# A change to a kernel

A Trainium2 kernel in raw Bass. Each change is traced through the code before it is run; then its result is given, and at the end why.

## The inputs

From the reference program:

~~~python
kernel_name = 'mk_cond_seq_d2_seqx_r2_1871d7'
~~~

The reference program's inputs, by name, type and shape:

~~~text
x: float32 [8, 512, 576]
cond_1152: float32 [8, 576]
L0_cond_W_qkv: float32 [576, 1728]
L0_cond_b_qkv: float32 [1728]
L0_cond_W_proj: float32 [576, 576]
L0_cond_b_proj: float32 [576]
L0_cond_W_fc1: float32 [576, 2304]
L0_cond_b_fc1: float32 [2304]
L0_cond_W_fc2: float32 [2304, 576]
L0_cond_b_fc2: float32 [576]
L0_cond_W_ada: float32 [576, 3456]
L0_cond_b_ada: float32 [3456]
L1_cond_P: float32 [576, 64]
L1_cond_W: float32 [2016, 576]
L1_cond_b: float32 [2016]
~~~

## The kernel

This version passes the check below. Parts that the changes do not touch are left out, as marked.

~~~python
import concourse.bass as bass
import numpy as np
from concourse import mybir
from contextlib import ExitStack
BATCH, TOKENS, C = 8, 512, 576
HEADS = 16
HD = C // HEADS
FF = 4 * C
RANK = 64
PAR = 128
KT = 4
REM = C - KT * PAR
HALF = C // 2
TT = TOKENS // PAR
# ... lines 15 to 20 left out
W_PARTS, A_PARTS = 2 * KT + 1, 2 * KT + 2
# ... lines 22 to 25 left out
FULL_PASSES = [(_w, _a, PAR) for _w, _a, _ in PASSES]
QK_COLS = 2 * C
QK_TILES = QK_COLS // PAR
RING = 4
# ... lines 30 to 39 left out
    return out
MOVES = {(s, p): 0 for s in range(RING) for p in range(2)}
MOVES_AFTER = []
for _t in range(QK_TILES):
    for _h, _k, _r, _n, _p in pieces(_t):
        MOVES[_h % RING, _t % 2] += 3
    MOVES_AFTER.append(dict(MOVES))
def last_tile(h):
# ... lines 48 to 75 stand in the diff
    if unit[0] in ("el", "rv"):
        return 0
    early = {"ln": True, "v": unit[1] == 0, "qk": unit[1] < EARLY_QK}[unit[0]]
    return 1 if early else 0
PBUF = [_n % 3 for _n in range(SLOTS - 4)] + [0, 1, 2, 1]
PBUF_BEFORE = [next(_n - _d for _d in range(1, SLOTS) if PBUF[(_n - _d) % SLOTS] == PBUF[_n]) for _n in range(SLOTS)]
def is_there(b, n):
    return not isinstance(b, int) or 0 <= b * SLOTS + n < BATCH * SLOTS
PARTS_AT = {n: [] for n in range(SLOTS)}
ENDS_AT = {n: [] for n in range(-2, SLOTS)}
POS, _uses = {}, 0
for _n, _u in FIRST_SLOT:
    _two = _u[0] in ("v", "qk", "p")
    _last = _n + (_two and _u not in IN_ONE_SLOT)
    for _part in range(2 if _two else 1):
        PARTS_AT[min(_n + _part, _last)].append((_u, _part))
    ENDS_AT[_last].append(_u)
# ... lines 93 to 96 left out
for _it in range(-1, BATCH + 1):
    for _n, _u in FIRST_SLOT:
# ... lines 99 to 101 left out
G_SHIFT = G_TABLE[1, FIRST_SLOT[0][1]] - G_ALL
assert G_ALL % 2 == 0 and G_SHIFT % 2 == 0
for _it in range(0, BATCH - 1):
    for _n, _u in FIRST_SLOT:
        if (_it, _u) in G_TABLE and (_it > 0 or shift(_u) > 0):
            assert G_TABLE[_it, _u] == _it * G_ALL + G_SHIFT + POS[_u]
def g_use(it, unit):
    return G_TABLE[it, unit] if isinstance(it, int) else it * G_ALL + (G_SHIFT + POS[unit])
def g_bank(it, unit):
    return (G_TABLE[it, unit] if isinstance(it, int) else POS[unit]) % 2
def build(nc, x, cond_t, w_ada, b_ada, w_qk, b_qk, w_v, b_v, w_proj, b_proj, w_fc1, b_fc1, w_fc2,
# ... lines 113 to 116 left out
    def sem(name):
        return every.enter_context(nc.semaphore(name))
# ... lines 119 to 123 left out
        engine.nop(nofuse=True)
    with every:
        PB = [every.enter_context(nc.psum_tensor(f"bank{i}", [PAR, 512], fp32)) for i in range(8)]
        ident = sb(every, "ident", [PAR, PAR])
        adaT = sb(every, "adaT", [PAR, 4, KT + 1, BATCH])
# ... lines 129 to 178 left out
        STAGES = [(src, dst, n, t) for src, dst, n in SPLITS for t in range(KT + 1)]
        PROJ = 2 * (KT + 1)
        xb = x.rearrange("b (t p) c -> b p t c", p=PAR)
        def load_x(engine, b, tt):
            engine.dma_start(xln[:, tt, :].unsqueeze(1), xb[bass.ds(b, 1), :, tt, :].rearrange("o p c -> p o c")).then_inc(x_in[tt], 16)
# ... lines 184 to 190 left out
        def invert(pool, b, part):
# ... lines 192 to 195 left out
            pool.tensor_scalar(rstd[:, 0, first:end], mv[:, first:end, 1], LN_EPS, None, ALU.add).then_inc(rstd_step, 1)
            pool.wait_ge(rstd_step, done + 1)
            pool.tensor_tensor(rstd[:, 1, first:end], rstd[:, 0, first:end], mhalf[:, first:end], ALU.pow).then_inc(rstd_step, 1)
        def normalise(dve, b, tt):
            dve.wait_ge(rstd_step, 4 * b + (4 if tt == TT - 1 else 2))
            dve.tensor_scalar(xln[:, tt, :], xln[:, tt, :], mv[:, tt, 0:1], rstd[:, 1, tt:tt + 1],
                              ALU.subtract, ALU.mult).then_inc(ln_norm, 1)
        with nc.Block() as block:
            @block.sync
            def _(sp):
# ... lines 206 to 222 left out
            def _(pool):
# ... lines 224 to 236 left out
                for i, (src, dst, n, t) in enumerate(STAGES):
# ... lines 238 to 243 left out
                    if i == 2:
                        for part in INVERT_AT.values():
                            invert(pool, 0, part)
            @block.scalar
            def _(act):
                act.wait_ge(cond_in, 16)
                act.activation(siluT[:, :, :], cond[:, :, :], ACT.Silu).then_inc(silu_done, 1)
                for i, (src, dst, n, t) in enumerate(STAGES):
                    rows = PAR if t < KT else REM
                    act.wait_ge(stage_in[i % 3], 16 * (i // 3 + 1))
                    act.activation(dst[0:rows, t if t < KT else 2 * KT, :], stage[i % 3][0:rows, 0:n], ACT.Copy).then_inc(hi_done, 1)
                act.wait_ge(hi_done, len(STAGES))
                act.activation(wlast[0:REM, :], f32(wp[0:REM, 2 * KT, :]), ACT.Copy).then_inc(wlast_done, 1)
            @block.vector
            def _(dve):
# ... lines 259 to 263 left out
                for t in range(KT + 1):
                    dve.tensor_scalar(bvb[:, t, :], bvb[:, t, :], bv[:, t:t + 1], None, ALU.mult).then_inc(bvb_done, 1)
# ... lines 266 to 273 left out
                def split_lo(i):
                    src, dst, n, t = STAGES[i]
                    dve.wait_ge(hi_done, i + 1)
                    if t < KT:
                        dve.tensor_tensor(dst[:, KT + t, :], stage[i % 3][:, 0:n], f32(dst[:, t, :]), ALU.subtract).then_inc(lo_done, 1)
                    else:
                        dve.tensor_tensor(dst[REM:PAR, 2 * KT, :], stage[i % 3][0:REM, 0:n], f32(dst[0:REM, 2 * KT, :]), ALU.subtract).then_inc(lo_done, 1)
                dve.wait_ge(bada_in, 16)
                for i, (c0, n) in enumerate(ADA_CHUNKS):
                    dve.wait_ge(ada_mm, i + 1)
                    dve.tensor_tensor(ada[:, c0:c0 + n], PB[i % 2][0:BATCH, 0:n], bada[:, c0:c0 + n], ALU.add).then_inc(ada_rows, 1)
# ... lines 285 to 290 left out
                for j in range(4):
                    for rows, f0, f1 in ((PAR, 0, KT), (REM, KT, KT + 1)):
                        dve.tensor_scalar(adaT[0:rows, j, f0:f1, :],
                                          PB[4][0:rows, 40 * j + 8 * f0:40 * j + 8 * f1].rearrange("p (f b) -> p f b", b=BATCH),
                                          float(j % 2), None, ALU.add).then_inc(adaT_done, 1)
# ... lines 296 to 298 left out
                for half in range(2):
                    dve.tensor_tensor(beff[:, half * HALF:(half + 1) * HALF], PB[2 + half][:, 0:HALF],
                                      bproj[:, half * HALF:(half + 1) * HALF], ALU.add).then_inc(beff_done, 1)
# ... lines 302 to 308 left out
            def _(pe):
# ... lines 310 to 342 left out
        hT = sb(acts, "hT", [PAR, A_PARTS, TOKENS], fp32r)
        vv = sb(acts, "vv", [PAR, TT, HEADS, 2 * HD + 1], fp32r)
# ... lines 345 to 363 left out
        pick = sb(acts, "pick", [PAR, HEADS])
        lower = sb(acts, "lower", [RANK, HEADS])
        scaled = carry[0:RANK, BLOCKS * BATCH:BLOCKS * BATCH + 2 * RANK]
        wrot = sb(acts, "wrot", [PAR, KT + 1, PAR])
        small = sb(acts, "small", [RANK, 7])
        minus1, inv, less1, twice, shifted, placed, factor = (small[:, i:i + 1] for i in range(7))
        G, M, S, O = PB[0:2], PB[2:4], PB[4:6], PB[6]
# ... lines 371 to 377 stand in the diff
        moved = {(s, p): sem(f"moved{s}{p}") for s in range(RING) for p in range(2)}
        m_full, m_read, mT, mrow_done = sem("m_full"), sem("m_read"), sem("mT"), sem("mrow_done")
        mrow_in = [sem("mrow_in0"), sem("mrow_in1")]
        s_full, exp_f, exp_hi, p_lo, pv = sem("s_full"), sem("exp_f"), sem("exp_hi"), sem("p_lo"), sem("pv")
        ot_done, oT, recip_done, o_read, o_norm = sem("ot_done"), sem("oT"), sem("recip_done"), sem("o_read"), sem("o_norm")
        early_moved = sem("early_moved")
        ax_full, ax_free = sem("ax_full"), sem("ax_free")
# ... lines 385 to 395 left out
        def run_phases(engine, slot, between=None):
# ... lines 397 to 401 left out
        def pivot_matrix(phase, h):
            return lu[h % 2] if phase else chol[h % 2]
        def has_next(b):
            return not isinstance(b, int) or 0 <= b < BATCH - 1
        def units(b, named):
            return [u for u in named if not isinstance(b, int) or (b, u) in G_TABLE]
        def v_use(b, half, tt):
            return g_use(b - shift(("v", half, tt)), ("v", half, tt))
        with nc.Block() as block:
            @block.sync
            def _(sp):
                for key in MOVES:
                    sp.sem_inc(moved[key], 16)
                sp.wait_ge(fixed, CONSTANTS)
                def load_wrot(b, i):
                    cols = bass.ds((RV * b + i) * PAR, PAR)
                    sp.dma_start(wrot[:, 0:KT, :], w_rot[0:KT * PAR, cols].rearrange("(k p) n -> p k n", p=PAR)).then_inc(wrot_in, 16)
# ... lines 419 to 425 stand in the diff
                            load_wrot(b + (i + 1) // RV, (i + 1) % RV)
                    for _, t in [u for u in units(b, ENDS_AT[n]) if u[0] == "qk"]:
                        bt = b + shift(("qk", t))
                        sp.wait_ge(g_free, g_use(b, ("qk", t)) + 3)
                        seen = set()
                        for h, is_k, r, rows, p0 in pieces(t):
                            if h not in seen:
                                if is_there(bt, TT * (h - RING)):
                                    sp.wait_ge(s_full, bt * SLOTS + TT * (h - RING + 1))
                                seen.add(h)
                            hi, lo = qkhi[t % 2][p0:p0 + rows, :], qklo[t % 2][p0:p0 + rows, :]
                            dst = (ks if is_k else qs)[h % RING]
                            for j, part in enumerate((hi, hi, lo) if is_k else (hi, lo, hi)):
                                sp.dma_start(f32(dst[j * HD + r:j * HD + r + rows, :]), f32(part)).then_inc(moved[h % RING, t % 2], 16)
                run(sp, slot)
            @block.gpsimd
            def _(pool):
# ... lines 443 to 449 left out
                def pick_rows(b, phase):
                    pool.wait_ge(row_ready, b * HEADS + 1 + phase)
                    alone(pool)
                    first = (b - phase * (BATCH // 2)) * HEADS
                    pool.tensor_copy(pick[:, :], ident[:, bass.ds(first, HEADS)]).then_inc(picked, 1)
                    pool.tensor_copy(lower[:, :], below[:, bass.ds(first, HEADS)]).then_inc(picked, 1)
                def cholesky_step(b, h):
                    base = (b * HEADS + h) * CHOLESKY_OPS + 1
                    old, new = chol[h % 2][0:RANK, :], chol[(h + 1) % 2][0:RANK, :]
                    pool.wait_ge(g_free, g_use(b, ("el", h)) + 3)
# ... lines 460 to 463 left out
                    pool.tensor_tensor(placed[:, :], prow[:, 0:1], pick[0:RANK, h:h + 1], ALU.mult).then_inc(elim, 1)
                    pool.wait_ge(elim, base + 2)
                    alone(pool)
                    pool.tensor_scalar(factor[:, :], old[:, 0:1], inv[:, :], lower[:, h:h + 1], ALU.mult, ALU.mult).then_inc(elim, 1)
                    pool.tensor_tensor(dcol[:, :], dcol[:, :], placed[:, :], ALU.add).then_inc(elim, 1)
                    pool.wait_ge(elim, base + 4)
                    alone(pool)
                    pool.tensor_scalar(scaled[:, 1:2 * RANK], prow[:, 1:2 * RANK], factor[:, :], None, ALU.mult).then_inc(elim, 1)
                    pool.tensor_copy(new[:, 2 * RANK - 1:2 * RANK], factor[:, :]).then_inc(elim, 1)
                    pool.wait_ge(elim, base + 6)
                    pool.tensor_tensor(new[:, 0:2 * RANK - 1], old[:, 1:2 * RANK], scaled[:, 1:2 * RANK], ALU.add).then_inc(elim, 1)
                    pool.wait_ge(elim, base + 7)
                    pool.sem_inc(row_ready, 1)
                def turn_to_signs():
# ... lines 478 to 480 left out
                    pool.tensor_tensor(chol[0][0:RANK, RANK:2 * RANK], chol[0][0:RANK, RANK:2 * RANK], ident[0:RANK, 0:RANK],
                                       ALU.add).then_inc(elim, 1)
                    pool.wait_ge(elim, base + 2)
                    alone(pool)
                    pool.tensor_scalar(lu[0][0:RANK, :], chol[0][0:RANK, 0:RANK], invroot[:, :], None, ALU.mult).then_inc(elim, 1)
# ... lines 486 to 488 left out
                def sign_step(b, h):
                    base = ((b - BATCH // 2) * HEADS + h) * SIGN_OPS + SIGNS
                    old, new = lu[h % 2][0:RANK, :], lu[(h + 1) % 2][0:RANK, :]
                    pool.wait_ge(g_free, g_use(b, ("el", h)) + 3)
# ... lines 493 to 495 left out
                    pool.tensor_scalar(twice[:, :], prow[:, 0:1], 0.0, 2.0, ALU.is_ge, ALU.mult).then_inc(elim, 1)
                    pool.tensor_scalar(less1[:, :], prow[:, 0:1], -1.0, None, ALU.add).then_inc(elim, 1)
                    pool.wait_ge(elim, base + 2)
                    pool.tensor_tensor(shifted[:, :], less1[:, :], twice[:, :], ALU.add).then_inc(elim, 1)
                    pool.tensor_tensor(placed[:, :], twice[:, :], pick[0:RANK, h:h + 1], ALU.mult).then_inc(elim, 1)
# ... lines 501 to 505 left out
                    pool.tensor_scalar(factor[:, :], old[:, 0:1], inv[:, :], lower[:, h:h + 1], ALU.mult, ALU.mult).then_inc(elim, 1)
                    pool.wait_ge(elim, base + 7)
                    alone(pool)
                    pool.tensor_scalar(scaled[:, 1:RANK], prow[:, 1:RANK], factor[:, :], None, ALU.mult).then_inc(elim, 1)
                    pool.wait_ge(elim, base + 8)
                    pool.tensor_tensor(new[:, 0:RANK - 1], old[:, 1:RANK], scaled[:, 1:RANK], ALU.add).then_inc(elim, 1)
# ... lines 512 to 517 left out
                def load_residual(b):
                    if not isinstance(b, int) or b < BATCH - 1:
                        pool.wait_ge(g_full, g_use(b, ("ln", KT)) + 1)
# ... lines 521 to 523 left out
                    pool.dma_start(xln[:, :, :].unsqueeze(1), xb[bass.ds(b, 1)].rearrange("o p t c -> p o t c")).then_inc(r_in, 16)
                    if not isinstance(b, int) or b >= 1:
                        pool.wait_ge(g_free, g_use(b, ("p", TT - 1, 1)) + 3)
                    pool.dma_start(gate[:, :], ada_d[bass.ds(b, 1), 2 * C:3 * C].partition_broadcast(PAR)).then_inc(gate_in, 16)
                def divide(b, n):
                    h = (n // TT - 1) % HEADS
                    pool.wait_ge(o_read, b * HEADS + n // TT + 1)
# ... lines 531 to 534 left out
                    else:
                        if h == EARLY and (not isinstance(b, int) or b >= 1):
                            pool.wait_ge(g_full, g_use(b, ("tr", TT - 1)) + 1)
                        head = oo[:, :, h * HD:(h + 1) * HD]
                    pool.tensor_tensor(head, oraw[h % 2][:, :, :], recip[h % 2][:, :].unsqueeze(2).to_broadcast([PAR, TT, HD]), ALU.mult).then_inc(o_norm, 1)
                def add_x(b, it, qt):
                    pool.wait_ge(r_in, 16 * (b + 1))
                    pool.wait_ge(g_free, g_use(it, ("p", qt, 1)) + 3)
                    pool.tensor_tensor(xln[:, qt, :], xln[:, qt, :], xo[qt % 2][:, :], ALU.add).then_inc(xo_done, 1)
                    pool.wait_ge(xo_done, b * TT + qt + 3)
                    pool.dma_start(x1b[bass.ds(b, 1), :, qt, :].rearrange("o p c -> p o c"), xln[:, qt, :].unsqueeze(1)).then_inc(x1_out[qt], 16)
                def slot(b, n, phase):
                    if n % TT == 3 and is_there(b, n - TT):
                        divide(b, n)
                    for _, qt, half in [u for u in units(b, ENDS_AT.get(n - 2, [])) if u[0] == "p"]:
                        if half == 1:
                            add_x(b - 1, b, qt)
                    if n == 0 and is_there(b, 0):
                        pick_rows(b, phase)
                    if n in STEP_SLOT and is_there(b, 0):
                        (sign_step if phase else cholesky_step)(b, STEP_SLOT[n])
                    if n in INVERT_AT and has_next(b):
                        invert(pool, b + 1, INVERT_AT[n])
                    if n in LOAD_AT and has_next(b):
                        load_next_x(b + 1, LOAD_AT[n])
                    if n == RESIDUAL_SLOT and is_there(b, 0):
                        load_residual(b)
                run_phases(pool, slot, turn_to_signs)
                for tt in range(TT):
                    pool.wait_ge(x1_out[tt], 16 * BATCH)
            @block.scalar
            def _(act):
# ... lines 567 to 579 stand in the diff
                    act.activation(vv[:, tt, 8 * half:8 * half + 8, 0:HD], G[g_bank(it, u)][:, 0:HALF].rearrange("p (h d) -> p h d", d=HD), ACT.Copy).then_inc(v_hi, 1)
                def qk_his(it, t):
                    u = ("qk", t)
                    b = it + shift(u)
                    act.wait_ge(g_full, g_use(it, u) + 1)
                    for (ring, parity), total in MOVES.items():
                        if parity == t % 2 and total:
                            before = MOVES_AFTER[t - 2][ring, parity] if t >= 2 else 0
                            act.wait_ge(moved[ring, parity], b * (16 * total) + 16 * (before + 1))
                    act.activation(qkhi[t % 2][:, :], G[g_bank(it, u)][:, :], ACT.Identity, bias=bqk[:, t:t + 1]).then_inc(qk_hi, 1)
                def a_his(it, qt):
                    u = ("tr", qt)
                    g = g_bank(it, u)
                    act.wait_ge(ax_full, (it - 1) * TT + qt + 1)
                    act.activation(aT[:, 0:KT, :], XA, ACT.Copy).then_inc(a_hi, 1)
                    act.wait_ge(g_full, g_use(it, u) + 1)
                    act.activation(aT[0:REM, 2 * KT, :], G[g][0:REM, 0:PAR], ACT.Copy).then_inc(a_hi, 1)
                    act.activation(aT[REM:PAR, 2 * KT, :], G[g][0:REM, 0:PAR], ACT.Copy).then_inc(a_hi, 1)
                def probabilities(b, n):
# ... lines 599 to 601 left out
                    act.activation(phi[PBUF[n]][:, :], S[n % 2][:, :], ACT.Exp, scale=SCALE).then_inc(exp_hi, 1)
                    if is_there(b, n - 2):
                        act.wait_ge(p_lo, b * SLOTS + n - 1)
                    act.activation(pf[n % 2][:, :], S[n % 2][:, :], ACT.Exp, scale=SCALE).then_inc(exp_f, 1)
                def take_o(b, n):
                    ho = b * HEADS + n // TT - 1
                    act.wait_ge(pv, b * SLOTS + n)
                    act.wait_ge(oT, ho + 1)
                    act.activation(ots[(n // TT - 1) % 2][:, :], O[0:2 * HD + 1, :], ACT.Copy).then_inc(ot_done, 1)
                def copy_mrow(b, h):
                    act.wait_ge(mT, b * HEADS + h + 1)
                    if is_there(b, TT * (h - 2)):
                        act.wait_ge(mrow_in[h % 2], b * (8 * HEADS) + 16 * (h // 2))
                    act.activation(mrow[h % 2][:, :], XM, ACT.Copy).then_inc(mrow_done, 1)
                def move_mrow(b, h):
                    act.wait_ge(mrow_done, b * HEADS + h + 2)
                    act.dma_start(f32(qs[h % RING][MROW:MROW + 1, :]), f32(mrow[h % 2][:, :])).then_inc(mrow_in[h % 2], 16)
                def move_early(b):
                    act.wait_ge(o_norm, b * HEADS + EARLY + 2)
                    if not isinstance(b, int) or b >= 1:
                        act.wait_ge(g_full, g_use(b, ("tr", TT - 1)) + 1)
                    act.activation(oo[:, :, 0:EARLY * HD], early[:, :, :], ACT.Copy).then_inc(early_moved, 1)
                def slot(b, n):
# ... lines 625 to 632 left out
                    if n == EARLY_SLOT and is_there(b, 0):
                        move_early(b)
                    for u in units(b, ENDS_AT.get(n - ACT_LAG, [])):
                        if u[0] == "ln":
# ... lines 637 to 639 left out
                        if u[0] == "qk":
                            qk_his(b, u[1])
                        if u[0] == "tr":
# ... lines 643 to 645 left out
            def _(dve):
                for i in range(RING):
                    dve.memset(f32(ks[i][:, :]), 1.0).then_inc(fixed, 1)
                dve.memset(f32(vv[:, :, :, :]), 1.0).then_inc(fixed, 1)
                dve.memset(f32(hT[REM:PAR, A_PARTS - 1, :]), 0.0).then_inc(fixed, 1)
                dve.memset(f32(aT[REM:PAR, A_PARTS - 1, :]), 1.0).then_inc(fixed, 1)
                dve.memset(wrot[REM:PAR, KT, :], 0.0).then_inc(fixed, 1)
# ... lines 653 to 667 stand in the diff
                def v_los(it, half, tt):
                    u = ("v", half, tt)
                    dve.wait_ge(v_hi, (it + shift(u)) * (2 * TT) + TT * half + tt + 1)
                    heads = vv[:, tt, 8 * half:8 * half + 8, :]
                    dve.tensor_tensor(heads[:, :, HD + 1:2 * HD + 1], G[g_bank(it, u)][:, 0:HALF].rearrange("p (h d) -> p h d", d=HD),
                                      f32(heads[:, :, 0:HD]), ALU.subtract).then_inc(g_free, 1)
                def qk_los(it, t):
                    u = ("qk", t)
                    dve.wait_ge(qk_hi, (it + shift(u)) * QK_TILES + t + 1)
                    dve.scalar_tensor_tensor(qklo[t % 2][:, :], G[g_bank(it, u)][:, :], bqk[:, t:t + 1], f32(qkhi[t % 2][:, :]),
                                             ALU.add, ALU.subtract).then_inc(g_free, 1)
                def a_los(it, qt):
                    g = g_bank(it, ("tr", qt))
# ... lines 681 to 683 left out
                    dve.tensor_tensor(aT[0:REM, A_PARTS - 1, :], G[g][0:REM, 0:PAR], f32(aT[0:REM, 2 * KT, :]),
                                      ALU.subtract).then_inc(g_free, 1)
                def gated(it, qt, half):
# ... lines 687 to 691 left out
                    dve.wait_ge(g_full, g_use(it, u) + 1)
                    dve.tensor_tensor(xo[qt % 2][:, cols], G[g_bank(it, u)][:, 0:HALF], gate[:, cols], ALU.mult).then_inc(g_free, 1)
                def take_row(it, h, phase):
                    u, width = ("el", h), pivot_matrix(phase, h).shape[1]
                    dve.wait_ge(g_full, g_use(it, u) + 1)
                    dve.tensor_copy(prow[:, 0:width], G[g_bank(it, u)][0:RANK, 0:width]).then_inc(g_free, 1)
                def take_rotation(it, i):
                    u = ("rv", i)
                    dve.wait_ge(g_full, g_use(it, u) + 1)
                    dve.tensor_copy(vT[:, bass.ds(RV * it + i, 1), :],
                                    G[g_bank(it, u)][:, 0:BATCH].unsqueeze(1)).then_inc(g_free, 1)
                def row_max(b, m):
                    dve.wait_ge(m_full, b * SLOTS + m + 1)
                    if m % TT == 0 and is_there(b, m - 2 * TT):
                        dve.wait_ge(mT, b * HEADS + m // TT - 1)
# ... lines 707 to 713 left out
                def read_o(b, n):
                    ho, i = b * HEADS + n // TT - 1, (n // TT - 1) % 2
# ... lines 716 to 719 left out
                    pair = view[:, :, 0:2 * (HD + 1)].rearrange("p t (two d) -> p t d two", two=2)[:, :, 0:HD, :]
                    dve.wait_ge(recip_done, ho + 1)
                    dve.tensor_reduce(oraw[i][:, :, :], pair, AX.X, ALU.add).then_inc(o_read, 1)
                def slot(b, n, phase):
                    if is_there(b, n + MAX_LEAD - 1):
                        row_max(b, n + MAX_LEAD - 1)
                    if is_there(b, n):
                        p_los(b, n)
# ... lines 728 to 735 stand in the diff
                        if u[0] == "v":
                            v_los(b, u[1], u[2])
                        if u[0] == "qk":
                            qk_los(b, u[1])
                        if u[0] == "tr":
# ... lines 741 to 750 stand in the diff
                        normalise(dve, b + 1, LN_NORM_AT[n])
                run_phases(dve, slot)
            @block.tensor
            def _(pe):
                pe.sem_inc(oT, 2)
                pe.wait_ge(fixed, CONSTANTS)
                def halves(part, passes):
# ... lines 758 to 760 left out
                def transpose_x(it, f):
                    rows = PAR if f < KT else REM
                    u = ("ln", f)
                    pe.wait_ge(g_free, g_use(it, u) + 1)
                    alone(pe)
                    for tt in range(TT):
                        if f == 0:
                            pe.wait_ge(ln_norm, (it + 1) * TT + tt + 1)
                        mm = pe.transpose(G[g_bank(it, u)][0:rows, tt * PAR:(tt + 1) * PAR], xln[:, tt, f * PAR:f * PAR + rows], ident[:, :])
                    mm.then_inc(g_full, 1)
# ... lines 771 to 776 stand in the diff
                                       wv[0:rows, w, half * HALF:(half + 1) * HALF], start=first, stop=last)
                    if part == 1:
                        mm.then_inc(g_full, 1)
# ... lines 780 to 786 stand in the diff
                        mm = pe.matmul(G[g_bank(it, u)][:, :], wqk[0:rows, w, t * PAR:(t + 1) * PAR], hT[0:rows, a, :],
                                       start=first, stop=last)
                    if part == 1:
                        mm.then_inc(g_full, 1)
                def transpose_out(it, qt):
                    u = ("tr", qt)
                    g = g_bank(it, u)
                    if qt == 0:
                        pe.wait_ge(o_norm, it * HEADS + 2)
                        pe.wait_ge(early_moved, it)
                    pe.wait_ge(o_read, it * HEADS + (TR_SLOT[qt] // TT + 1 if is_there(it, 0) else 1))
                    if is_there(it, TR_SLOT[qt] + 5):
                        pe.wait_ge(mrow_done, it * HEADS + (TR_SLOT[qt] + 5) // TT + 2)
# ... lines 800 to 802 left out
                    pe.wait_ge(g_free, g_use(it, u) + 1)
                    alone(pe)
                    pe.transpose(G[g][0:REM, 0:PAR], oo[:, qt, KT * PAR:C], ident[:, :]).then_inc(g_full, 1)
                def project(it, qt, half, part):
                    u = ("p", qt, half)
                    cols = slice(half * HALF, (half + 1) * HALF)
                    bank = G[g_bank(it, u)][:, 0:HALF]
                    if part == 0:
                        pe.wait_ge(g_free, g_use(it, u) + 1)
                        if half == 0:
                            pe.wait_ge(ax_free, (it - 1) * TT + qt + 1)
                            pe.wait_ge(g_free, g_use(it, ("tr", qt)) + 3)
                    for (w, a, rows), first, last in halves(part, FULL_PASSES):
                        weights = wlast[:, cols] if last else wp[0:rows, w, cols]
                        mm = pe.matmul(bank, aT[0:rows, a, :], weights, start=first, stop=last)
                    if part == 1:
                        mm.then_inc(g_full, 1)
                def broadcast_row(it, h, phase):
                    u, matrix = ("el", h), pivot_matrix(phase, h)
                    pe.wait_ge(g_free, g_use(it, u) + 1)
                    pe.wait_ge(picked, 2 * it + 2)
                    pe.wait_ge(row_ready, it * HEADS + h + 1 + phase)
                    alone(pe)
                    pe.matmul(G[g_bank(it, u)][:, 0:matrix.shape[1]], pick[:, h:h + 1].to_broadcast([PAR, PAR]), matrix[:, :],
                              start=True, stop=True).then_inc(g_full, 1)
                def rotation_rows(it, i):
                    u = ("rv", i)
                    pe.wait_ge(g_free, g_use(it, u) + 1)
                    pe.wait_ge(wrot_in, (RV * it + i) * 32 + 32)
                    alone(pe)
                    for t in range(KT + 1):
                        mm = pe.matmul(G[g_bank(it, u)][:, 0:BATCH], wrot[:, t, :], siluT[:, t, :], start=(t == 0), stop=(t == KT))
                    mm.then_inc(g_full, 1)
                def scores_for_max(b, m):
                    h, bm = m // TT % HEADS, b + m // SLOTS
# ... lines 838 to 846 left out
                def transpose_max(b, h):
                    pe.wait_ge(m_read, b * SLOTS + TT * (h + 1) + 2)
                    pe.wait_ge(mrow_done, b * HEADS + h + 1)
                    if is_there(b, TT * (h - 3)):
                        pe.wait_ge(o_read, b * HEADS + h - 1)
                    pe.transpose(XM, negm[h % 2][:, :], ident[:, :]).then_inc(mT, 1)
                def scores(b, m):
                    h, kt = m // TT % HEADS, m % TT
                    if kt == 0:
                        pe.wait_ge(mrow_in[h % 2], b * (8 * HEADS) + 16 * (m // TT // 2 + 1))
# ... lines 857 to 860 left out
                def values(b, n):
                    h, kt = n // TT, n % TT
                    if kt == 0:
                        pe.wait_ge(ot_done, b * HEADS + h + 1)
                    if h % 8 == 0:
                        pe.wait_ge(g_free, v_use(b, h // 8, kt) + 3)
# ... lines 867 to 870 left out
                def transpose_o(b, n):
                    ho, i = b * HEADS + n // TT - 1, (n // TT - 1) % 2
                    pe.wait_ge(ot_done, ho + 2)
                    pe.wait_ge(o_read, ho + 1)
                    if is_there(b, n + 3):
                        pe.wait_ge(mrow_done, b * HEADS + (n + 3) // TT + 2)
                    for _, qt in [u for u in units(b, ENDS_AT[n - 2] if n > 1 else []) if u[0] == "tr"]:
# ... lines 878 to 882 left out
                def slot(b, n, phase):
# ... lines 884 to 891 left out
                    for u, part in PARTS_AT[n]:
                        if not units(b, [u]):
                            continue
                        if u[0] == "ln":
# ... lines 896 to 898 left out
                        if u[0] == "qk":
                            qk_tile(b, u[1], part)
                        if u[0] == "tr":
# ... lines 902 to 904 left out
                        if u[0] == "el":
                            broadcast_row(b, u[1], phase)
                        if u[0] == "rv":
# ... lines 908 to 937 left out
        def chunk_normalise(dve, n, tt):
            dve.wait_ge(rstd2_step, 2 * (n * CT + tt) + 2)
            dve.tensor_scalar(xa[:, :], xa[:, :], mv2[:, 0:1], rstd2[:, 1:2], ALU.subtract, ALU.mult).then_inc(ln2, 1)
        def chunk_invert(pool, n, tt):
# ... lines 942 to 944 left out
            pool.tensor_scalar(rstd2[:, 0:1], mv2[:, 1:2], LN_EPS, None, ALU.add).then_inc(rstd2_step, 1)
# ... lines 946 to 973 left out
        WS = []
# ... lines 975 to 986 left out
        with nc.Block() as block:
            @block.sync
            def _(sp):
# ... lines 990 to 1000 left out
            def _(pool):
                def load(n):
                    src, _, _, rows = WS[n]
# ... lines 1004 to 1018 left out
            def _(act):
                for n, (src, hi, lo, rows) in enumerate(WS):
                    act.wait_ge(wst_in[n % NS], 16 * (n // NS + 1))
                    act.activation(hi, wst[n % NS][0:rows, :], ACT.Copy).then_inc(whi, 1)
            @block.vector
            def _(dve):
# ... lines 1025 to 1029 left out
                step(dve.tensor_scalar(upper[0:RANK, :], below[:, :], 2.0, 1.0, ALU.mult, ALU.add))
# ... lines 1031 to 1037 left out
                for b in range(2):
                    half = slice(b * RANK, (b + 1) * RANK)
                    dve.memset(same[half, half], 1.0).then_inc(skew_set, 1)
                    for j in range(2):
                        rows = slice(j * RANK, (j + 1) * RANK)
                        dve.tensor_tensor(skew[half, :, half].rearrange("p q (k two) -> p two k q", two=2)[:, j, :, :],
                                          vT[rows, :, :].rearrange("p k (q two) -> p two k q", two=2)[:, b, :, :],
                                          upper[rows, :].rearrange("p (k two) -> p two k", two=2)[:, j, :].unsqueeze(2).to_broadcast([RANK, BLOCKS, PAIRS]),
                                          ALU.mult).then_inc(skew_set, 1)
                dve.wait_ge(skew_set, 8)
                step(dve.tensor_tensor(y1[:, :, :], skew[:, :, :], skew[:, :, :], ALU.mult))
                dve.tensor_reduce(sq_sum[:, :], y1[:, :, :], AX.X, ALU.add).then_inc(rmm_in, 1)
                chunk_statistics(dve, 0, 0)
                step(dve.tensor_tensor(su[0:RANK, :], scol[:, :], invroot[:, :], ALU.mult))
                step(dve.tensor_copy(su[RANK:PAR, :], su[0:RANK, :]))
                dve.wait_ge(ut_mm, 1)
                for half in range(2):
                    dve.tensor_scalar(UT[:, half * HALF:(half + 1) * HALF], PB[6 + half][:, 0:HALF], su[:, 0:1], None, ALU.mult).then_inc(ut_done, 1)
# ... lines 1056 to 1061 left out
                step(dve.tensor_scalar(half_of[:, :, :], over[:, :, :], -0.5, 1.0, ALU.mult, ALU.add))
                n = SQUARINGS
                while n > 1:
                    n //= 2
                    step(dve.tensor_tensor(half_of[:, 0:n, :], half_of[:, 0:n, :], half_of[:, n:2 * n, :], ALU.mult))
                step(dve.tensor_tensor(skew[:, :, :], skew[:, :, :], half_of[:, 0, :].unsqueeze(2).to_broadcast(SQ), ALU.mult))
                dve.tensor_scalar(nskew[:, :, :], skew[:, :, :], -1.0, None, ALU.mult).then_inc(rmm_in, 1)
# ... lines 1069 to 1074 left out
                def series(out, c0, c1, c2, c3):
                    step(dve.tensor_scalar(flat(out), flat(y1), c1, None, ALU.mult))
                    step(dve.scalar_tensor_tensor(out=flat(out), in0=flat(y2), scalar=c2, in1=flat(out), op0=ALU.mult, op1=ALU.add))
                    if c3:
                        step(dve.scalar_tensor_tensor(out=flat(out), in0=flat(y3), scalar=c3, in1=flat(out), op0=ALU.mult, op1=ALU.add))
                    step(dve.tensor_scalar(flat(RT), flat(eye8), c0, None, ALU.mult))
                    step(dve.tensor_tensor(flat(out), flat(out), flat(RT), ALU.add))
# ... lines 1082 to 1087 left out
                step(dve.tensor_tensor(flat(ev), flat(ev), PB[6][:, :], ALU.add))
                step(dve.tensor_copy(flat(R), flat(od)))
                series(od, c[1], c[3], c[5], 0.0)
                dve.tensor_tensor(flat(od), flat(od), PB[7][:, :], ALU.add).then_inc(rmm_in, 1)
                dve.wait_ge(rmm, 7)
                dve.tensor_tensor(flat(R), flat(ev), PB[5][:, :], ALU.add).then_inc(sq_done, 1)
                dve.tensor_tensor(flat(RT), flat(ev), PB[5][:, :], ALU.subtract).then_inc(sq_done, 1)
                dve.sem_inc(sq_done, 2)
                with dve.Fori(0, SQUARINGS) as k:
                    dve.wait_ge(sq_done, 4 * k + 4)
                    dve.tensor_copy(take[:, :], over[:, bass.ds(k, 1), :].rearrange("p o b -> p (o b)")).then_inc(take_set, 1)
                    dve.wait_ge(take_set, k + 1)
                    for g, batches in enumerate(GROUPS):
# ... lines 1101 to 1104 left out
                        for m, bank in ((R, PB[2 * g]), (RT, PB[2 * g + 1])):
# ... lines 1106 to 1121 left out
            def _(pe):
# ... lines 1123 to 1176 left out
        Y, F, G = PB[0:4], PB[4:6], PB[6:8]
        EXTRAS = {1: ("t", 0), 2: ("z", 0), 3: ("o", 0), 4: ("t", 1), 5: ("z", 1), 6: ("o", 1), 9: ("ln", 0), 13: ("ln", 1)}
        STATS_AT, NORM_AT = {6: 0, 11: 1}, {7: 0, 12: 1}
        K_POS = {("t", 0): 0, ("z", 0): 2, ("o", 0): 3, ("t", 1): 5, ("z", 1): 7, ("o", 1): 8, ("ln", 0): 10, ("ln", 1): 12}
# ... lines 1181 to 1207 left out
        with nc.Block() as block:
            @block.sync
            def _(sp):
                sp.wait_ge(padded, PADS)
                def load_xa(n, tt):
                    if tt == 1:
                        sp.wait_ge(k_full, k_use(n - 1, ("ln", 0)) + 2)
                    elif not isinstance(n, int) or n >= 1:
                        sp.wait_ge(k_full, k_use(n - 2, ("ln", 1)) + 2)
                    return xa[:, :].unsqueeze(1)
                def chunk(b, j):
                    n = b * NC + j
                    bn, first = (b, (j + 1) * CT) if j + 1 < NC else (b + 1, 0)
                    if chunk_exists(n + 1) and chunk_exists(n):
                        sp.dma_start(load_xa(n + 1, 0), x1c[bass.ds(bn, 1), :, first, :].rearrange("o p c -> p o c")).then_inc(xa_in, 16)
                    if j == 0 and chunk_exists(n):
# ... lines 1224 to 1228 left out
                        sp.dma_start(gate2[:, :], ada_d[bass.ds(b, 1), 5 * C:6 * C].partition_broadcast(PAR)).then_inc(gate2_in, 16)
# ... lines 1230 to 1233 left out
                        sp.dma_start(ecur[:, 0:KT, :].unsqueeze(1), e_d[bass.ds(b, 1), :, 0:KT * RANK].rearrange("o p (f e) -> p o f e", e=RANK)).then_inc(e_in, 16)
                        sp.dma_start(ecur[0:REM, KT, :].unsqueeze(1), e_d[bass.ds(b, 1), 0:REM, KT * RANK:(KT + 1) * RANK].rearrange("o p e -> p o e")).then_inc(e_in, 16)
                    if chunk_exists(n - 1):
                        bp, jp = (b, j - 1) if j else (b - 1, NC - 1)
                        sp.wait_ge(out_done, 2 * CT * n)
                        sp.dma_start(outc[bass.ds(bp, 1), :, jp * CT:(jp + 1) * CT, :].rearrange("o p t c -> p o t c"), xs[:, :, :].unsqueeze(1)).then_inc(xs_out, 16)
                        sp.wait_ge(xs_out, 16 * n)
                        alone(sp)
                    if chunk_exists(n):
                        sp.dma_start(xs[:, :, :].unsqueeze(1), x1c[bass.ds(b, 1), :, j * CT:(j + 1) * CT, :].rearrange("o p t c -> p o t c")).then_inc(xs_in, 16)
                    if chunk_exists(n + 1):
                        sp.dma_start(load_xa(n + 1, 1), x1c[bass.ds(bn, 1), :, first + 1, :].rearrange("o p c -> p o c")).then_inc(xa_in, 16)
                run_chunks(sp, chunk)
            @block.gpsimd
            def _(pool):
                def chunk(b, j):
                    n = b * NC + j
                    if chunk_exists(n - 1):
                        for k in range(2 * CT):
# ... lines 1253 to 1256 left out
                            pool.tensor_tensor(xs[:, tt, cols], xs[:, tt, cols], yg[k % 2], ALU.add).then_inc(x2_done, 1)
                    if j == 0 and chunk_exists(n):
                        pool.wait_ge(gate2_in, 32 * (b + 1))
                        pool.tensor_tensor(gb2[:, :], gate2[:, :], gb2[:, :], ALU.mult).then_inc(gb2_done, 1)
# ... lines 1261 to 1263 left out
                    if chunk_exists(n):
                        pool.wait_ge(xs_in, 16 * (n + 1))
                        for tt in range(CT):
                            pool.tensor_tensor(xs[:, tt, :], xs[:, tt, :], gb2[:, :], ALU.add).then_inc(xs_biased, 1)
# ... lines 1268 to 1271 left out
            def _(act):
                def chunk(b, j):
                    n = b * NC + j
                    for ft in range(FT):
                        m = n * FT + ft
                        if chunk_exists(n):
# ... lines 1278 to 1280 left out
                            act.activation(ghi[ft % 2][:, :], F[ft % 2][:, 0:CH], ACT.Gelu_apprx_tanh, bias=b1[:, ft:ft + 1]).then_inc(gelu_hi, 1)
                            act.activation(F[ft % 2][:, 0:CH], F[ft % 2][:, 0:CH], ACT.Gelu_apprx_tanh, bias=b1[:, ft:ft + 1]).then_inc(gelu_f, 1)
                        unit = EXTRAS.get(ft - 1)
                        if unit and unit[0] == "z" and extra_exists(n, unit):
                            act.wait_ge(k_full, k_use(n, unit) + 1)
                            for row in (0, RANK):
                                act.activation(dz_high[row:row + RANK, :], G[K_POS[unit] % 2][0:RANK, 0:PAR], ACT.Copy).then_inc(dz_hi, 1)
                        if unit and unit[0] == "ln" and extra_exists(n, unit):
# ... lines 1289 to 1292 left out
                            act.activation(h[:, 0:KT, span], main[:, :].rearrange("p (f t) -> p f t", t=PAR), ACT.Copy).then_inc(h_hi, 1)
                            act.wait_ge(mod_done, i * (KT + 1) + KT + 1)
                            act.activation(h[0:REM, 2 * KT, span], rest[0:REM, 0:PAR], ACT.Copy).then_inc(h_hi, 1)
                            act.activation(h[REM:PAR, 2 * KT, span], rest[0:REM, 0:PAR], ACT.Copy).then_inc(h_hi, 1)
                run_chunks(act, chunk)
            @block.vector
            def _(dve):
# ... lines 1300 to 1312 left out
                def gated(bp, n):
                    dve.wait_ge(fc2_mm, (n + 1) * FT)
                    dve.wait_ge(gate2_in, 32 * (bp + 1))
                    for k in range(2 * CT):
# ... lines 1317 to 1319 left out
                        dve.tensor_tensor(yg[k % 2], Y[k][:, 0:HALF], gate2[:, k % 2 * HALF:(k % 2 + 1) * HALF], ALU.mult).then_inc(y_read, 1)
                def modulate(it, bn, tt):
                    unit = ("ln", tt)
                    for f in range(KT + 1):
                        rows, bank = (PAR, G[K_POS[unit] % 2]) if f < KT else (REM, G[(K_POS[unit] + 1) % 2])
                        at = bank[0:rows, f % KT * PAR:(f % KT + 1) * PAR]
                        if f in (0, KT):
                            dve.wait_ge(k_full, k_use(it, unit) + f // KT + 1)
                        dve.tensor_scalar(at, at, adaT[0:rows, 3, f, bass.ds(bn, 1)], adaT[0:rows, 2, f, bass.ds(bn, 1)],
                                          ALU.mult, ALU.add).then_inc(mod_done, 1)
# ... lines 1330 to 1338 left out
                def take(it, unit):
# ... lines 1340 to 1342 left out
                    if kind == "t":
                        if tt == 0:
                            dve.wait_ge(x2_done, 2 * CT * it)
                        dve.tensor_copy(x2T[:, 0:KT, :], G[pos % 2][:, :].rearrange("p (f t) -> p f t", t=PAR)).then_inc(k_free, 1)
                        dve.wait_ge(k_full, use + 2)
                        dve.tensor_copy(x2T[0:REM, KT, :], G[(pos + 1) % 2][0:REM, 0:PAR]).then_inc(k_free, 1)
# ... lines 1349 to 1352 left out
                    else:
                        for half in range(2):
# ... lines 1355 to 1357 left out
                            dve.tensor_tensor(xs[:, tt, cols], xs[:, tt, cols], G[(pos + half) % 2][:, 0:HALF], ALU.add).then_inc(k_free, 1)
# ... lines 1359 to 1384 left out
            def _(pe):
# ... lines 1386 to 1404 left out
                def extra(b, j, unit):
# ... lines 1406 to 1436 left out
                    else:
                        for half in range(2):
                            pe.wait_ge(k_free, use + 2)
                            alone(pe)
                            bank, cols = (here, there)[half][:, 0:HALF], slice(half * HALF, (half + 1) * HALF)
                            pe.matmul(bank, dz_high[:, :], U2[:, cols], start=True, stop=False)
                            pe.matmul(bank, dz_low[:, :], U2[:, cols], start=False, stop=True).then_inc(k_full, 1)
                def chunk(b, j):
                    n = b * NC + j
                    for ft in range(FT):
                        if chunk_exists(n) and ft + 1 < FT:
                            fc1(n * FT + ft + 1, ft + 1, h2T[j % 2])
                        if ft + 1 == FT and chunk_exists(n + 1):
                            pe.wait_ge(k_free, k_use(n, ("ln", 1)) + 4)
# ... lines 1451 to 1456 left out
def lay_out(inputs):
    def get(name):
        return np.asarray(inputs[name])
# ... lines 1460 to 1505 left out
~~~

## The check

Each version is built for the chip and then run in the instruction-level simulator with its race detector on. The run must end, and the outputs must be finite and agree with the reference within bounds. A version can fail by a data race, a semaphore race, a deadlock, NaN or inf, wrong values, a read of memory that it has not written, or a refusal by the build. The simulator fills memory that was never written with NaN and refuses most reads of bytes that still belong to an earlier tile.

## Change 1, to the kernel above

~~~diff
--- before.py
+++ after.py
@@ -48,28 +48,30 @@
     return -(-2 * HD * (h + 1) // PAR) - 1
 SLOTS = TT * HEADS
 EARLY_QK = 3
-FIRST_SLOT = [(0, ("v", 1, 0)), (2, ("v", 1, 1)), (4, ("qk", 3)), (6, ("v", 1, 2)), (7, ("tr", 0)), (9, ("p", 0, 0)),
-              (11, ("p", 0, 1)), (11, ("tr", 1)), (12, ("qk", 4)), (14, ("p", 1, 0)), (15, ("qk", 5)), (17, ("p", 1, 1)),
-              (19, ("tr", 2)), (20, ("v", 1, 3)), (21, ("p", 2, 0)), (22, ("p", 2, 1)), (23, ("tr", 3)), (24, ("qk", 6)),
-              (26, ("p", 3, 0)), (28, ("p", 3, 1)), (31, ("qk", 7)), (36, ("qk", 8)), (41, ("ln", 0)), (42, ("ln", 1)),
-              (43, ("ln", 2)), (44, ("ln", 3)), (45, ("ln", 4)), (48, ("qk", 0)), (50, ("v", 0, 0)), (52, ("qk", 1)),
-              (54, ("v", 0, 1)), (57, ("v", 0, 2)), (59, ("qk", 2)), (61, ("v", 0, 3)), (10, ("rv", 0)), (18, ("rv", 1)), (30, ("rv", 2)), (56, ("rv", 3))]
+FIRST_SLOT = [(1, ("v", 1, 0)), (3, ("qk", 3)), (6, ("v", 1, 1)), (7, ("tr", 0)), (9, ("qk", 4)), (11, ("p", 0, 0)),
+              (12, ("rv", 0)), (13, ("p", 0, 1)), (14, ("qk", 5)), (15, ("tr", 1)), (17, ("p", 1, 0)), (18, ("p", 1, 1)),
+              (19, ("tr", 2)), (21, ("p", 2, 0)), (22, ("p", 2, 1)), (23, ("tr", 3)), (25, ("qk", 6)), (26, ("p", 3, 0)),
+              (28, ("p", 3, 1)), (30, ("v", 1, 2)), (31, ("v", 1, 3)), (34, ("qk", 7)), (36, ("rv", 1)), (38, ("qk", 8)),
+              (41, ("ln", 0)), (42, ("ln", 1)), (43, ("ln", 2)), (45, ("ln", 3)), (46, ("ln", 4)), (47, ("rv", 2)),
+              (49, ("v", 0, 0)), (50, ("qk", 0)), (52, ("qk", 1)), (55, ("v", 0, 1)), (56, ("rv", 3)), (57, ("qk", 2)),
+              (59, ("v", 0, 2)), (62, ("v", 0, 3))]
 RV = 4
-BROADCAST_SLOT = {h: TT * h + 1 for h in range(HEADS)} | {0: 2, 10: 40, 11: 46}
+BROADCAST_SLOT = {h: TT * h + 1 for h in range(HEADS)}
 FIRST_SLOT = sorted(FIRST_SLOT + [(_n, ("el", _h)) for _h, _n in BROADCAST_SLOT.items()], key=lambda at: (at[0], at[1][0] != "el"))
-IN_ONE_SLOT = [("v", 1, 2), ("v", 1, 3), ("p", 0, 1), ("p", 1, 0), ("p", 2, 0), ("p", 2, 1)]
+IN_ONE_SLOT = [("v", 1, 2), ("v", 0, 0), ("v", 0, 1), ("v", 0, 3), ("p", 0, 0), ("p", 0, 1), ("p", 1, 0), ("p", 2, 0), ("p", 2, 1), ("p", 3, 1)]
 TR_SLOT = [_n for _n, _u in FIRST_SLOT if _u[0] == "tr"]
+FIRST_OF_H = [u for _, u in FIRST_SLOT if u[0] == "qk" and u[1] < EARLY_QK or u[0] == "v" and u[1] == 0][0]
 assert all(_n % TT == TT - 1 for _n in TR_SLOT)
 MAX_LEAD = 10
-LOAD_AT = {16: 0, 23: 1, 27: 2, 33: 3}
-STAT_AT = {20: 0, 27: 1, 31: 2, 36: 3}
-INVERT_AT = {33: (0, 3), 37: (3, 4)}
-LN_NORM_AT = {34: 0, 35: 1, 37: 2, 39: 3}
+LOAD_AT = {18: 0, 23: 1, 27: 2, 32: 3}
+STAT_AT = {21: 0, 26: 1, 30: 2, 35: 3}
+INVERT_AT = {31: (0, 3), 36: (3, 4)}
+LN_NORM_AT = {32: 0, 34: 1, 38: 2, 39: 3}
 RESIDUAL_SLOT = 48
 EARLY = 5
-EARLY_SLOT = 28
+EARLY_SLOT = 38
 ACT_LAG, DVE_LAG = 1, 1
-STEP_SLOT = {(38 if _h == 9 else TT * _h + 3): _h for _h in range(HEADS)}
+STEP_SLOT = {BROADCAST_SLOT[_h] + 1: _h for _h in range(HEADS)}
 def shift(unit):
     if unit[0] in ("tr", "p"):
         return -1
@@ -371,7 +373,7 @@
         OW = 2 * HD + 2
         X, XM, XA = PB[7][:, 0:TT * OW], PB[7][0:TT, 0:PAR], PB[7][:, :].rearrange("p (f t) -> p f t", t=PAR)
         CONSTANTS = RING + 5
-        modulated, hT_hi = sem("modulated"), sem("hT_hi")
+        hT_hi = sem("hT_hi")
         g_full, g_free = sem("g_full"), sem("g_free")
         v_hi = sem("v_hi")
         qk_hi = sem("qk_hi")
@@ -419,7 +421,7 @@
                     sp.dma_start(wrot[0:REM + 1, KT, :], w_rot[KT * PAR:C + 1, cols]).then_inc(wrot_in, 16)
                 load_wrot(0, 0)
                 def slot(b, n):
-                    for _, i in [u for u in units(b, ENDS_AT.get(n - 2, [])) if u[0] == "rv"]:
+                    for _, i in [u for u in units(b, ENDS_AT[n]) if u[0] == "rv"]:
                         if not isinstance(b, int) or RV * b + i + 1 < RV * BATCH:
                             sp.wait_ge(g_full, g_use(b, ("rv", i)) + 1)
                             alone(sp)
@@ -567,13 +569,13 @@
                 act.sem_inc(ot_done, 1)
                 act.sem_inc(mrow_done, 1)
                 def hT_his(it, f):
-                    act.wait_ge(modulated, (it + 1) * (KT + 1) + f + 1)
-                    bank = G[g_bank(it, ("ln", f))]
-                    if f < KT:
-                        act.activation(hT[:, f, :], bank[:, :], ACT.Copy).then_inc(hT_hi, 1)
-                    else:
-                        act.activation(hT[0:REM, 2 * KT, :], bank[0:REM, :], ACT.Copy).then_inc(hT_hi, 1)
-                        act.activation(hT[REM:PAR, 2 * KT, :], bank[0:REM, :], ACT.Copy).then_inc(hT_hi, 1)
+                    rows = PAR if f < KT else REM
+                    bank = G[g_bank(it, ("ln", f))][0:rows, :]
+                    grow, add = (adaT[0:rows, j, f, bass.ds(it + 1, 1)] for j in (1, 0))
+                    act.wait_ge(g_full, g_use(it, ("ln", f)) + 1)
+                    for dst in (hT[:, f, :],) if f < KT else (hT[0:REM, 2 * KT, :], hT[REM:PAR, 2 * KT, :]):
+                        act.activation(dst, bank, ACT.Identity, bias=add, scale=grow).then_inc(hT_hi, 1)
+                    act.activation(bank, bank, ACT.Identity, bias=add, scale=grow).then_inc(hT_hi, 1)
                 def v_his(it, half, tt):
                     u = ("v", half, tt)
                     act.wait_ge(g_full, g_use(it, u) + 1)
@@ -653,15 +655,9 @@
                 dve.sem_inc(g_free, 2)
                 dve.sem_inc(m_read, 2)
                 dve.sem_inc(o_read, 1)
-                def modulate(it, f):
-                    rows = PAR if f < KT else REM
-                    bank = G[g_bank(it, ("ln", f))][0:rows, :]
-                    dve.wait_ge(g_full, g_use(it, ("ln", f)) + 1)
-                    dve.tensor_scalar(bank, bank, adaT[0:rows, 1, f, bass.ds(it + 1, 1)], adaT[0:rows, 0, f, bass.ds(it + 1, 1)],
-                                      ALU.mult, ALU.add).then_inc(modulated, 1)
                 def hT_los(it, f):
                     rows = PAR if f < KT else REM
-                    dve.wait_ge(hT_hi, (KT + 2) * (it + 1) + (f + 1 if f < KT else KT + 2))
+                    dve.wait_ge(hT_hi, (2 * KT + 3) * (it + 1) + (2 * f + 2 if f < KT else 2 * KT + 3))
                     part = hT[0:rows, KT + f if f < KT else A_PARTS - 1, :]
                     hi = hT[0:rows, f if f < KT else 2 * KT, :]
                     dve.tensor_tensor(part, G[g_bank(it, ("ln", f))][0:rows, :], f32(hi), ALU.subtract).then_inc(g_free, 1)
@@ -728,8 +724,10 @@
                     if n % TT == 2 and is_there(b, n - TT):
                         read_o(b, n)
                     for u in units(b, ENDS_AT[n]):
-                        if u[0] == "ln":
-                            modulate(b, u[1])
+                        if u[0] == "el":
+                            take_row(b, u[1], phase)
+                        if u[0] == "rv":
+                            take_rotation(b, u[1])
                     for u in units(b, ENDS_AT.get(n - DVE_LAG, [])):
                         if u[0] == "ln":
                             hT_los(b, u[1])
@@ -741,10 +739,6 @@
                             a_los(b, u[1])
                         if u[0] == "p":
                             gated(b, u[1], u[2])
-                        if u[0] == "el":
-                            take_row(b, u[1], phase)
-                        if u[0] == "rv":
-                            take_rotation(b, u[1])
                     if n in STAT_AT and has_next(b):
                         statistics(dve, b + 1, STAT_AT[n])
                     if n in LN_NORM_AT and has_next(b):
@@ -771,6 +765,8 @@
                 def v_tile(it, half, tt, part):
                     u = ("v", half, tt)
                     if part == 0:
+                        if u == FIRST_OF_H:
+                            pe.wait_ge(g_free, g_use(it, ("ln", KT)) + 3)
                         pe.wait_ge(g_free, g_use(it, u) + 1)
                     for (w, a, rows), first, last in halves(part, FULL_PASSES):
                         mm = pe.matmul(G[g_bank(it, u)][:, 0:HALF], hT[0:rows, a, tt * PAR:(tt + 1) * PAR],
@@ -780,7 +776,7 @@
                 def qk_tile(it, t, part):
                     u = ("qk", t)
                     if part == 0:
-                        if t == 0:
+                        if u == FIRST_OF_H:
                             pe.wait_ge(g_free, g_use(it, ("ln", KT)) + 3)
                         pe.wait_ge(g_free, g_use(it, u) + 1)
                     for (w, a, rows), first, last in halves(part, FULL_PASSES):
~~~

### Trace

**Step 1. The diff, hunk by hunk.**
- Tables: `FIRST_SLOT` gets new slots. `el` is now at 4h+1 with no exceptions. `IN_ONE_SLOT` grows. `FIRST_OF_H` is new. `LOAD_AT`, `STAT_AT`, `INVERT_AT`, `LN_NORM_AT`, `EARLY_SLOT` and `STEP_SLOT` move.
- Semaphores: `modulated` goes; `hT_hi` stays.
- SP: the next `wrot` load follows `ENDS_AT[n]` instead of two slots later.
- ACT `hT_his`: the modulation moves here, from bank G into `hT`, then in place on the bank.
- DVE: `modulate` is removed and the `hT_hi` counts change.
- DVE slot: `take_row` and `take_rotation` leave the lagged loop for the immediate `ENDS_AT[n]` loop, which runs before it. Both increment `g_free`.
- PE: `v_tile` and `qk_tile` wait for the last `ln` when they are `FIRST_OF_H`.

**Step 2. Modulation on ACT.** Per batch the increments are 2 for each f < 4 and 3 for f = 4, 11 in all, equal to 2·KT+3. DVE waits for 2f+2 or 11, that is, until after the in-place write of the bank. For it = -1 the offset is 0 and f = 0 waits for 2; for it = 0, f = 4, it waits for 22. ScalarE may read PSUM and write it in a 4-byte dtype; G is fp32. Scale and bias are [rows, 1] slices of `adaT`, written in an earlier block. The in-place write follows the reads on the same engine. The counts close.

**Step 3. `FIRST_OF_H`.** The first entry with `qk` below 3 or `v` half 0 is (49, ("v", 0, 0)), before (50, ("qk", 0)). The moved wait lands on the first reader of the new `hT`. Old `hT` readers end with `qk` 8 at 38–39, ahead of `ln` 0 at 41 on PE, and ACT waits for the `g_full` of that transpose. This holds.

**Step 4. Table arithmetic.** There are 8 `v`, 9 `qk`, 4 `tr`, 8 `p`, 5 `ln`, 16 `el` and 4 `rv`: 54 uses, even. The prologue uses `ln` 5 + `v` half 0 4 + early `qk` 3 = 12. Iteration 0 lacks the 12 `tr` and `p`, so the shift is 0, also even. Every `tr` slot (7, 15, 19, 23) is 3 mod 4. The assertions hold, though the body at lines 99–101 is left out.

**Step 5. How G is handed back.** G has two banks, taken alternately in use order. Before use u PE waits `g_free >= u + 1`; `dve.sem_inc(g_free, 2)` starts it at 2. The wait therefore means u-1 releases, which is meant to be uses 0 to u-2. A consumer of unit u waits `g_use + 3`, meaning u+1 releases, its own included. Both readings are right only if DVE releases in use order. Question: does the DVE slot still do that?

Previously all releases came from the one lagged loop, in `ENDS_AT` order. Now slot n first releases `el` and `rv` ending at n, then the other units ending at n-1.

**Step 6. First trip, it = 0, by hand.**
- Slot 1: `el` 0 is use 12, `v` (1, 0) is use 13 (slots 1–2).
- Slot 3: `qk` 3 is use 14. It is not in `IN_ONE_SLOT`, so it ends at 4.
- Slot 5: `el` 1 is use 15.
- Slot 6: `v` (1, 1) is use 16, in the same bank as `qk` 3.

DVE slot 1 releases use 12. Slot 3 releases use 13 (lagged). With the prologue's 12 that is 14 releases, so `g_free` is 16. PE's `broadcast_row` for use 15 waits for 16 and goes. DVE slot 5 runs the immediate loop first: `take_row(b, 1)` waits `g_full >= 16`, copies, and raises `g_free` to 17. Only afterwards does the lagged loop reach `qk_los(b, 3)`, which waits for ACT's `qk_hi`, reads the bank of use 14, writes `qklo[1]` and raises `g_free` to 18. Release order is 12, 13, 15, 14.

**Step 7. Who is let through by 17.** SP at slot 4 waits `g_free >= g_use(b, ("qk", t)) + 3` = 14 + 3 = 17. The release of `el` 1 meets it. SP then issues DMAs that read `qkhi[1]` and `qklo[1]`. `take_row` waits for nothing from ACT on `qk` 3, and `qk_los` has not run. SP's remaining wait there is `s_full`, a count of PE score matmuls. For head 5 it asks for 4·(5-4+1) = 8 scores. The lines of `scores` that would tie PE to DVE are partly left out, but no printed wait ties those matmuls to `qk_los` of tile 3. So the DMA reads `qklo[1]` unordered with its write.

**Step 8. PE on the same count.** `v_tile` for use 16 has one applicable printed wait, `g_free >= 17`, also met by `el` 1. It writes the bank of use 14, which DVE's `qk_los` may still be reading. The PSUM page says two engines on one bank and quadrant at once collide, and that the hardware neither arbitrates nor stalls. Does in-order PE help? No: `el` 1 precedes `v` (1, 1) and waits only for 16.

**Step 9. Is it an isolated slot?** No. The same inversion arises wherever `el` or `rv` follows a unit ending in the slot before: `p` (0, 0) at 11 with `rv` 0 at 12; `p` (3, 1) at 28 with `el` 7 at 29; `v` (1, 3) ending at 32 with `el` 8 at 33; `qk` 7 ending at 35 with `rv` 1 at 36; `ln` 4 at 46 with `rv` 2 at 47; `v` (0, 1) at 55 with `rv` 3 at 56; `v` (0, 2) ending at 60 with `el` 15 at 61. `qk` 1 ends at 53, the slot of `el` 13, so its release trails by a whole slot. At 47, `v` (0, 0) still needs the releases through `rv` 2, a count that cannot be reached without `ln` 4; that one reader is covered.

**Step 10. Could it stop instead?** For `el` as use u+1, PE needs u releases, so one unreleased predecessor is tolerated and two would lock. At slots 5, 12, 29, 33, 36, 47, 53, 56 and 61 exactly one predecessor is unreleased. At 9, 17, 21, 25 and 45 the predecessors ended two slots earlier and are released. No cycle shows.

**Step 11. Is it a semaphore race?** Every later `g_free` increment comes from the DVE queue in program order, so value 17 always comes from the same instruction. The order is fixed; it merely certifies the wrong unit.

**Step 12. Remaining places.** `STEP_SLOT` at `el` + 1 waits `g_use + 3`, a count that includes the trailing release; late but safe. `load_wrot` waits for `g_full` of `rv`, after the last matmul. The `INVERT_AT` and `LN_NORM_AT` pairs keep statistics (30, 35) before inversion (31, 36) before normalising (32, 39).

**Step 13. Weighing.** The release inversion is certain on every schedule, because it is program order on DVE. From the first iteration it leaves the `qklo` DMA and the reuse of a PSUM bank unordered with `qk_los`. The race detector should report that before any value is compared; wrong values or NaN would be consequences. The forecast is a data race.

Verdict before the run: it fails with a data race (chance of passing: 8 in 100).

### Result

The version failed with a data race.

~~~text
PsumBankConflict: PSUM bank conflict (core 0): PE WRITE(bank0) and the earlier DVE READ(bank0) both use PSUM bank 0, partitions 0-31, and nothing orders them: the earlier instruction is DVE instruction #108 and engine PE is only synchronized with DVE instructions through #107.
Prior Instruction I-9502 : DVE TensorScalarPtr wait:S[qk_hi]>=4 out=[dt.float32r@qklo1_set:[[512, 128], [1, 512]]] in=[dt.float32@bank0_set:[[512, 128], [1, 512]], dt.float32@bqk_set+3:[[9, 128], [1, 1]], dt.float32@qkhi1_set:[[512, 128], [1, 512]]] op0=AluOpType.add reverse0=False op1=AluOpType.subtract reverse1=False apply_transpose=False is_tensor_scalar_addr=False is_scalar_tensor_tensor=True is_tensor_tensor_scan=False negate_second_output=False  update:S[g_free]++1
Current Instruction I-14754 :  PE Matmult wait:S[g_free]>=17 out=[dt.float32@bank0_set:[[512, 128], [1, 288]]] in=[dt.float32r@wv_set+288:[[5184, 128], [1, 288]], dt.float32r@hT_set+128:[[5120, 128], [1, 128]]] start_tensor_calc=True stop_tensor_calc=False tile_size=(128, 128) tile_position=(0, 0) 
~~~

## Trying a fix

Step 8 found it: `v` (1, 1), the PE Matmult waiting for `g_free` 17, is certified by `el` 1 (DVE #107), while `qk_los` of tile 3 (#108) still reads bank 0. Releases must follow use order; step 9's `qk` 1 before `el` 13 also needs an earlier end.

~~~diff
--- before.py
+++ after.py
@@ -59,5 +59,5 @@
 BROADCAST_SLOT = {h: TT * h + 1 for h in range(HEADS)}
 FIRST_SLOT = sorted(FIRST_SLOT + [(_n, ("el", _h)) for _h, _n in BROADCAST_SLOT.items()], key=lambda at: (at[0], at[1][0] != "el"))
-IN_ONE_SLOT = [("v", 1, 2), ("v", 0, 0), ("v", 0, 1), ("v", 0, 3), ("p", 0, 0), ("p", 0, 1), ("p", 1, 0), ("p", 2, 0), ("p", 2, 1), ("p", 3, 1)]
+IN_ONE_SLOT = [("qk", 1), ("v", 1, 2), ("v", 0, 0), ("v", 0, 1), ("v", 0, 3), ("p", 0, 0), ("p", 0, 1), ("p", 1, 0), ("p", 2, 0), ("p", 2, 1), ("p", 3, 1)]
 TR_SLOT = [_n for _n, _u in FIRST_SLOT if _u[0] == "tr"]
 FIRST_OF_H = [u for _, u in FIRST_SLOT if u[0] == "qk" and u[1] < EARLY_QK or u[0] == "v" and u[1] == 0][0]
@@ -724,9 +724,4 @@
                     if n % TT == 2 and is_there(b, n - TT):
                         read_o(b, n)
-                    for u in units(b, ENDS_AT[n]):
-                        if u[0] == "el":
-                            take_row(b, u[1], phase)
-                        if u[0] == "rv":
-                            take_rotation(b, u[1])
                     for u in units(b, ENDS_AT.get(n - DVE_LAG, [])):
                         if u[0] == "ln":
@@ -740,4 +735,9 @@
                         if u[0] == "p":
                             gated(b, u[1], u[2])
+                    for u in units(b, ENDS_AT[n]):
+                        if u[0] == "el":
+                            take_row(b, u[1], phase)
+                        if u[0] == "rv":
+                            take_rotation(b, u[1])
                     if n in STAT_AT and has_next(b):
                         statistics(dve, b + 1, STAT_AT[n])
~~~

The lagged releases now precede `take_row` and `take_rotation`, and `qk` 1 ends at 52, so its release at 53 precedes `el` 13. Recounting the whole table gives releases in use order, and each use starts after the slot that releases the use two before it. Totals and bank parity stay. The risk is a wait in a left-out line, or another fault of the new tables that this race hid; that looks moderate. Chance of passing: 82 in 100.

The patched version passed the check.

The pass confirms that the patched order raises no race or deadlock in the simulator; the patched version was not run on a chip. The patch cures the fault. It gives up `qk` 1's split over slots 52 and 53, and within a DVE slot `take_row` and `take_rotation` now come after the lagged work. No run tested the `IN_ONE_SLOT` hunk alone. Moving `el` 13 to slot 54 would also restore that order, but would break 4h+1.

## Why change 1 failed

DVE hands back the two G banks by one counter, `g_free`, so a count names a unit only if releases follow use order. That rule comes from the code. The PSUM page says the hardware does not arbitrate such overlaps: when the two accesses coincide, a chip raises an error and the read mostly returns wrong data. The earlier kernel had these waits too, protected by releasing everything in one lagged loop.

The trace in hindsight. The forecast of a data race was right. Steps 6 and 8 decided it, and they hold.

Step 7's second race, the `qklo[1]` DMA, was not reported. It rests on `pieces` and parts of `scores`, which are left out, so it remains unconfirmed. The patched version removes its opening, because there `qk_los` itself brings `g_free` to 17.

Step 9's remark on `qk` 1 and `el` 13 follows from the table, and the patched version ends that unit at 52; no run reported that pair. The failing run leaves step 10's finding of no cycle untested beyond the failing point.

To carry over. When consumers that share one counting semaphore are moved to different places in a slot, list the order of increments against the order of uses, including units that end in the same slot or the one before.
